# A change to a kernel

A Trainium2 kernel in raw Bass. Each change is traced through the code before it is run; then its result is given, and at the end why.

## The inputs

The reference program's inputs, by name, type and shape:

~~~text
L0_attn_x: float32 [1, 4096, 256]
L0_attn_ln_w: float32 [256]
L0_attn_ln_b: float32 [256]
L0_attn_W_in: float32 [256, 768]
L0_attn_conv_w: float32 [384, 3]
L0_attn_A: float32 [16, 16]
L0_attn_Bm: float32 [16, 384]
L0_attn_Cm: float32 [384, 16]
L0_attn_W_out: float32 [384, 256]
L0_ffn_sim_matrix: float32 [256, 16]
L0_ffn_gates: float32 [16]
L0_ffn_q_proj: float32 [16, 256, 128]
L0_ffn_k_proj: float32 [16, 256, 128]
L0_ffn_v_proj: float32 [16, 256, 128]
L0_ffn_o_proj: float32 [16, 128, 256]
L0_c: float32 [1, 256]
L0_wmod: float32 [256, 1536]
~~~

## The kernel

This version passes the check below. Parts that the changes do not touch are left out, as marked.

~~~python
from contextlib import ExitStack
import concourse.bass as bass
from concourse import mybir
F32 = mybir.dt.float32
F32R = mybir.dt.float32r
ALU = mybir.AluOpType
ACT = mybir.ActivationFunctionType
AX_X = mybir.AxisListType.X
def adaln_block_kernel(nc, x, ln_w, ln_b, w_in, conv_w, a_mat, a_mat_t, bm_t, cm_t, w_out,
                       sim, gates, q_proj, k_proj, v_proj, o_proj, cond, wmod, out):
    P = 128
    N, C = x.shape
# ... lines 13 to 19 left out
    TT = BT // P
    NB = N // BT
    NT = N // P
# ... lines 23 to 30 left out
    x2_dram = nc.dram_tensor("x2_scratch", (N, C), F32).ap()
# ... lines 32 to 35 left out
    def tok_view(ap):
        return ap.rearrange("(n p) c -> p n c", p=P)
    def upto(i, p, per, k=0):
        return i * (2 * per) + (p * per + k)
    def wait(eng, sem, value):
        if not isinstance(value, int) or value > 0:
            eng.wait_ge(sem, value)
# ... lines 43 to 51 left out
        def wait(self):
            self.eng.wait_ge(self.sem, self.base + self.n)
    def slots(eng, body):
        body(0, 0, 2)
        body(0, 1, 2)
        with eng.Fori(1, NB // 2 - 1) as i:
# ... lines 58 to 61 left out
    def following(i, p):
        return (i, 1) if p == 0 else (i + 1, 0)
# ... lines 64 to 66 left out
    with ExitStack() as whole:
# ... lines 68 to 71 left out
        def sem(name):
            return whole.enter_context(nc.semaphore(name))
# ... lines 74 to 290 left out
        def tiles(i, p, t=0, n=1):
            return bass.ds(i * (2 * TT) + p * TT + t, n)
# ... lines 293 to 298 left out
        with nc.Block() as block:
            @block.sync
            def _(sp):
                xv = tok_view(x)
# ... lines 303 to 350 left out
                def x2_store(i, p):
                    sp.wait_ge(x2_ready, upto(i, p, 1, 1))
                    sp.dma_start(tok_view(x2_dram)[:, tiles(i, p, 0, TT), :], x2).then_inc(x2_out, 16)
                def x_load(i, p):
                    sp.wait_ge(r_ready, upto(i, p, 1, 0))
                    sp.dma_start(xt, xv[:, tiles(i, p, 0, TT), :]).then_inc(x_in, 16)
# ... lines 357 to 364 left out
                def slot(i, p, ahead):
                    if ahead >= 2:
                        x_load(i + 1, p)
                    if ahead >= 1:
                        states_round(*following(i, p))
                        x2_store(*following(i, p))
# ... lines 371 to 397 left out
            def _(pool):
# ... lines 399 to 473 left out
                def slot(i, p, ahead):
                    if ahead:
                        pieces(ahead, following(i, p), (i + 1, p))
                slots(pool, slot)
            @block.scalar
            def _(act):
# ... lines 480 to 617 left out
                def slot(i, p, ahead):
                    if ahead:
                        pieces(ahead, following(i, p), (i + 1, p), lambda t: evacuate(i, p, t))
# ... lines 621 to 639 left out
            def _(dve):
# ... lines 641 to 758 left out
                def route_piece(n, i, p):
# ... lines 760 to 820 left out
                    else:
                        link.wait()
                        nc.vector.tensor_copy(w_all[:, tiles(i, p, 0, TT), :], w_cur[:, p]).then_inc(w_ready, 1)
# ... lines 824 to 935 left out
                def slot(i, p, ahead):
                    c, a = following(i, p), (i + 1, p)
# ... lines 938 to 968 left out
            def _(pe):
# ... lines 970 to 1116 left out
                def slot(i, p, ahead):
                    c, a = following(i, p), (i + 1, p)
# ... lines 1119 to 1127 left out
                                    w_part[:, k, e].rearrange("p t h -> p (t h)"),
                                    start=(k == 0 and n == 0), stop=(k == KC - 1 and n == 2))
                        ins.then_inc(moe_mm, 1)
                        if s == 4 and not (isinstance(i, int) and 2 * i + p == 0):
                            qk_transposes(*before(i, p), TT - 1)
                        if e == 4 and t:
                            qk_transposes(i, p, t - 1)
                        r = s - late(i, p)
                        if ahead:
                            if r == 0:
                                carry_piece(*c)
                            if r in SCAN_AT:
                                scan_piece(SCAN_AT[r], *c)
                            if r == PE_Y:
                                y_piece(*c, ahead)
                            if r == PE_OUT:
                                out_piece(*c)
                            if r == PE_TRANSPOSE_H2:
                                h2_transposes(*c)
                            if r == PE_LOGITS:
                                logits_piece(*c)
                        if ahead >= 2:
                            if r == PE_TRANSPOSE_N2:
                                n2_transposes(*a)
                            if PE_PROJECT <= r < PE_PROJECT + 2 * FI:
                                project(r - PE_PROJECT, *a)
                            if r == PE_BU:
                                input_term(*a)
                        if not ahead and s >= MAX_FROM and (s - MAX_FROM) % 2 == 0 and (s - MAX_FROM) // 2 < MAX_EARLY:
                            max_piece((s - MAX_FROM) // 2)
                    if ahead == 0:
                        qk_transposes(i, p, TT - 1)
                slots(pe, slot)
        one.close()
        three = whole.enter_context(ExitStack())
        sb = alloc(three)
        k_lo = sb("k_lo", [P, N], F32R)
        v_hi = sb("v_hi", [P, NT, H], F32R)
        v_lo = sb("v_lo", [P, NT, H], F32R)
        o_hi = sb("o_hi", [P, E, C], F32R)
        o_lo = sb("o_lo", [P, E, C], F32R)
        o_stage = k_t.rearrange("p (e c) -> p e c", e=E)
        PB = 3
        pf = sb("pf", [P, PB, BT])
        p_hi = sb("p_hi", [P, PB, BT], F32R)
        p_lo = sb("p_lo", [P, PB, BT], F32R)
        p_sum = carve([2, BT], at=2 * N + 2 * BT)
        ot_hi = sb("ot_hi", [P, 2, BT], F32R)
        ot_lo = sb("ot_lo", [P, 2, BT], F32R)
        neg_max = sb("neg_max", [P, TT])
        shift_diag = sb("shift_diag", [P, 2, BT], F32R)
        act_half = sb("act_half", [P, PB, 2, C])
        w_out_s = sb("w_out_s", [P, 2, TT, E])
        y = carve([2, C], at=2 * N + 4 * BT)
        yo = carve([2, C], at=2 * N + 4 * BT + 2 * C)
        act_total = carve([2, C], at=2 * N + 4 * BT + 4 * C)
        x2b = sb("x2b", [P, TT, C])
        o_in = sem("o_in")
        k_lo_ready = sem("k_lo_ready")
        v_hi_ready = sem("v_hi_ready")
        v_lo_ready = sem("v_lo_ready")
        o_hi_ready = sem("o_hi_ready")
        o_lo_ready = sem("o_lo_ready")
        q_lo_ready = sem("q_lo_ready")
        neg_max_ready = sem("neg_max_ready")
        diag_ready = sem("diag_ready")
        o_scaled = sem("o_scaled")
        act_scaled = sem("act_scaled")
        act_summed = sem("act_summed")
        s_mm = sem("s_mm")
        pf_ready = sem("pf_ready")
        p_hi_ready = sem("p_hi_ready")
        p_lo_ready = sem("p_lo_ready")
        p_summed = sem("p_summed")
        pv_mm = sem("pv_mm")
        sum_mm = sem("sum_mm")
        inv_sum_ready = sem("inv_sum_ready")
        w_out_ready = sem("w_out_ready")
        ot_hi_ready = sem("ot_hi_ready")
        ot_lo_ready = sem("ot_lo_ready")
        o_mm = sem("o_mm")
        y_acc = sem("y_acc")
        yo_ready = sem("yo_ready")
        x2_in = sem("x2_in")
        tail_scaled = sem("tail_scaled")
        tail_summed = sem("tail_summed")
        tail_acc = sem("tail_acc")
        out_done = [sem("out_done0"), sem("out_done1")]
        S_BANK, MAX_BANK, O_BANK, Y_BANK = 0, 2, 3, 5
        MAX_BANKS = (MAX_BANK, 7)
        SUM_BANK = Y_BANK
        MAX_AT, n = {}, 0
        for j in range(NT):
            MAX_AT[j] = [n + m for m in range(2 if j % 5 == 4 else 1) if n + m < NT]
            n += len(MAX_AT[j])
        MAX_DONE = max(j for j in range(NT) if MAX_AT[j]) + 1
        O_FROM = NT - 11
        LAG = 2
        PAIRS = E // 2
        assert TT * PAIRS == NT and TT * KG == NT
        TAIL_BANKS = (5, 6, 0, 1, 2, 7)
        act_part = p_sum[:, 0].rearrange("p (a c) -> p a c", a=2)
        class Split:
            def __init__(self, act_pairs):
                self.act_pairs = act_pairs
                self.act_per_tile = len(act_pairs)
                self.dve_first = min(n for n in range(PAIRS) if n not in act_pairs)
                self.adds = 2 * len(act_pairs) - 1
                self.act_per_block = TT * len(act_pairs)
                self.dve_per_block = 2 * (NT - self.act_per_block)
            def by_act(self, j):
                return j % PAIRS in self.act_pairs
            def n_act(self, j):
                return sum(self.by_act(m) for m in range(j))
            def n_dve(self, j):
                return 2 * (j - self.n_act(j))
        MAIN, TAIL = Split((1, 4, 6)), Split((0, 2, 4, 6))
        def last_user(j):
            return j - PB + 1 if j >= PB else max(m for m in range(NT) if m % PB == j) + 1 - NT
        def cycle(eng, start, body, finish):
            start()
            body(0, 0, True, False)
            body(0, 1, False, False)
            with eng.Fori(1, NB // 2 - 1) as i:
                body(i, 0, False, False)
                body(i, 1, False, False)
            body(NB // 2 - 1, 0, False, False)
            body(NB // 2 - 1, 1, False, True)
            finish()
        with nc.Block() as block:
            @block.sync
            def _(sp):
# ... lines 1260 to 1276 stand in the diff
            def _(pool):
                def add_halves(i, p, j):
                    t, m = j // PAIRS, MAIN.n_act(j)
                    first = j % PAIRS == MAIN.act_pairs[0]
                    done = upto(i, p, TT * MAIN.adds, t * MAIN.adds + 2 * (m - t * MAIN.act_per_tile) - (not first))
                    halves = [act_half[:, m % PB, n] for n in range(2)]
                    total = act_total[:, t % 2]
                    pool.wait_ge(act_scaled, upto(i, p, MAIN.act_per_block, m + 1))
                    if first:
                        wait(pool, yo_ready, upto(i, p, TT, t - 1))
                        nc.gpsimd.tensor_tensor(total, halves[0], halves[1], ALU.add).then_inc(act_summed, 1)
                    else:
                        for n in range(2):
                            pool.wait_ge(act_summed, done + n)
                            nc.gpsimd.tensor_tensor(total, total, halves[n], ALU.add).then_inc(act_summed, 1)
                def finish_tile(i, p, t):
                    pool.wait_ge(y_acc, upto(i, p, MAIN.dve_per_block, MAIN.n_dve((t + 1) * PAIRS)))
                    pool.wait_ge(act_summed, upto(i, p, TT * MAIN.adds, (t + 1) * MAIN.adds))
                    wait(pool, out_done[t % 2], upto(i, p, 16 * TT // 2, 16 * (t // 2)))
                    nc.gpsimd.tensor_tensor(yo[:, t % 2], y[:, t % 2], act_total[:, t % 2], ALU.add
                                            ).then_inc(yo_ready, 1)
                def scale_o(n):
                    if n == 0:
                        pool.wait_ge(o_in, 16)
                    pair = slice(2 * n, 2 * n + 2)
                    nc.gpsimd.tensor_tensor(o_stage[:, pair], o_stage[:, pair],
                                            modv[:, 5:6, :].to_broadcast([P, 2, C]), ALU.mult).then_inc(o_scaled, 1)
                def low_v(g):
                    pool.wait_ge(v_hi_ready, g + 1)
                    keys = slice(g * TT, (g + 1) * TT)
                    nc.gpsimd.tensor_tensor(v_lo[:, keys], v_all[:, keys], v_hi[:, keys].bitcast(F32), ALU.subtract
                                            ).then_inc(v_lo_ready, 1)
                def body(i, p, first, last):
                    if first:
                        low_v(0)
                    for j in range(NT):
                        pool.wait_ge(pf_ready, upto(i, p, NT, j + 1))
                        if j == 0:
                            wait(pool, sum_mm, upto(i, p, 1, -1))
                            apart(pool)
                            nc.gpsimd.tensor_copy(p_sum[:, p], pf[:, 0]).then_inc(p_summed, 1)
                        else:
                            pool.wait_ge(p_summed, upto(i, p, NT, j))
                            nc.gpsimd.tensor_tensor(p_sum[:, p], p_sum[:, p], pf[:, j % PB], ALU.add
                                                    ).then_inc(p_summed, 1)
                        if first and j % 2 == 1 and j // 2 < NB - 1:
                            low_v(j // 2 + 1)
                        if first and O_FROM - 1 <= j < O_FROM - 1 + E // 2:
                            scale_o(j - O_FROM + 1)
                        if not first:
                            if j >= LAG and MAIN.by_act(j - LAG):
                                add_halves(*before(i, p), j - LAG)
                            if j % PAIRS == LAG + 1 and j >= PAIRS:
                                finish_tile(*before(i, p), j // PAIRS - 1)
                    if not first:
                        for j in range(NT - LAG, NT):
                            if MAIN.by_act(j):
                                add_halves(*before(i, p), j)
                        finish_tile(*before(i, p), TT - 1)
                def finish():
                    done = 0
                    for j in range(NT):
                        if not TAIL.by_act(j):
                            continue
                        t, a = j // PAIRS, TAIL.n_act(j)
                        halves = [pf[:, a % PB, n * C:(n + 1) * C] for n in range(2)]
                        total = act_part[:, t % 2]
                        pool.wait_ge(tail_scaled, a + 1)
                        if j % PAIRS == TAIL.act_pairs[0]:
                            wait(pool, yo_ready, NT - TT + t - 1 if t >= 2 else 0)
                            nc.gpsimd.tensor_tensor(total, halves[0], halves[1], ALU.add).then_inc(tail_summed, 1)
                            done += 1
                        else:
                            for n in range(2):
                                pool.wait_ge(tail_summed, done)
                                nc.gpsimd.tensor_tensor(total, total, halves[n], ALU.add).then_inc(tail_summed, 1)
                                done += 1
                cycle(pool, lambda: None, body, finish)
            @block.scalar
            def _(act):
# ... lines 1357 to 1393 left out
                def body(i, p, first, last):
                    more = not last and not (isinstance(i, int) and i == NB // 2 - 1)
                    for j in range(NT):
# ... lines 1397 to 1404 left out
                        if not last and j == MAX_DONE + 2:
                            build_diag(*following(i, p))
                        act.wait_ge(s_mm, upto(i, p, NT, j + 1))
                        wait(act, p_summed, upto(i, p, NT, last_user(j)))
                        wait(act, p_lo_ready, upto(i, p, NT, last_user(j)))
                        wait(act, pv_mm, upto(i, p, NT, last_user(j)))
                        buf = j % PB
                        nc.scalar.activation(pf[:, buf], ps[:, S_BANK + j % 2, :], ACT.Exp, scale=SCALE
                                             ).then_inc(pf_ready, 1)
                        nc.scalar.activation(p_hi[:, buf], ps[:, S_BANK + j % 2, :], ACT.Exp, scale=SCALE
                                             ).then_inc(p_hi_ready, 1)
                        if not first and j >= LAG and MAIN.by_act(j - LAG):
                            scale_half(*before(i, p), j - LAG)
                    if not first:
                        for j in range(NT - LAG, NT):
                            if MAIN.by_act(j):
                                scale_half(*before(i, p), j)
                    if more:
                        split_q(i + 1, p)
                    act.wait_ge(pv_mm, upto(i, p, NT, NT))
                    wait(act, o_mm, upto(i, p, NT, -NT))
                    nc.scalar.copy(ot_hi[:, p], ps[:, O_BANK + p, :]).then_inc(ot_hi_ready, 1)
                def finish():
                    act.wait_ge(w_out_ready, NB)
                    act.wait_ge(p_summed, NB * NT)
                    act.wait_ge(p_lo_ready, NB * NT)
                    for j in range(NT):
                        if not TAIL.by_act(j):
                            continue
                        t, a = j // PAIRS, TAIL.n_act(j)
                        act.wait_ge(o_mm, (NB - 1) * NT + j + 1)
                        if a >= PB:
                            tile, of = divmod(a - PB, TAIL.act_per_tile)
                            act.wait_ge(tail_summed, tile * TAIL.adds + 2 * of + 1)
                        for n in range(2):
                            e = 2 * (j % PAIRS) + n
                            ins = nc.scalar.mul(pf[:, a % PB, n * C:(n + 1) * C],
                                                ps[:, TAIL_BANKS[j % len(TAIL_BANKS)], n * C:(n + 1) * C],
                                                w_out_s[:, 1, t, e:e + 1])
                        ins.then_inc(tail_scaled, 1)
                cycle(act, start, body, finish)
            @block.vector
            def _(dve):
                def split_q(i, p):
                    dve.wait_ge(q_hi_ready, upto(i, p, 1, 1))
                    nc.vector.tensor_tensor(q_lo[:, p], q_st[:, p], q_hi[:, p].bitcast(F32), ALU.subtract
                                            ).then_inc(q_lo_ready, 1)
                def low_k(g):
                    dve.wait_ge(k_hi_ready, g + 1)
                    keys = slice(g * BT, (g + 1) * BT)
                    nc.vector.tensor_tensor(k_lo[:, keys], k_t[:, keys], k_hi[:, keys].bitcast(F32), ALU.subtract
                                            ).then_inc(k_lo_ready, 1)
                def low_o(n):
                    dve.wait_ge(o_hi_ready, n + 1)
                    pair = slice(2 * n, 2 * n + 2)
                    nc.vector.tensor_tensor(o_lo[:, pair], o_stage[:, pair], o_hi[:, pair].bitcast(F32), ALU.subtract
                                            ).then_inc(o_lo_ready, 1)
                def max_piece(i, p, j):
                    dve.wait_ge(max_mm, upto(i, p, NT, j + 1))
                    t, g = divmod(j, KG)
                    nc.vector.tensor_reduce(mx[:, t, g:g + 1], ps[:, MAX_BANKS[j % 2], :], AX_X, ALU.max
                                            ).then_inc(max_red, 1)
                def max_all(i, p):
                    dve.wait_ge(max_red, upto(i, p, NT, NT))
                    wait(dve, diag_ready, upto(i, p, 1, 0))
                    nc.vector.tensor_reduce(neg_max[:], mx[:], AX_X, ALU.max, negate=True).then_inc(neg_max_ready, 1)
                def start():
                    split_q(0, 0)
                    low_k(0)
                    for t in range(TT):
                        dve.wait_ge(max_mm, NT - TT + t + 1)
                        nc.vector.tensor_reduce(mx[:, t, KG - 1:KG], ps[:, MAX_BANK + t, :], AX_X, ALU.max
                                                ).then_inc(max_red, 1)
                    max_all(0, 0)
                def low_part(i, p, j):
                    dve.wait_ge(p_hi_ready, upto(i, p, NT, j + 1))
                    wait(dve, pv_mm, upto(i, p, NT, last_user(j)))
                    nc.vector.tensor_tensor(p_lo[:, j % PB], pf[:, j % PB], p_hi[:, j % PB].bitcast(F32),
                                            ALU.subtract).then_inc(p_lo_ready, 1)
                def accumulate(i, p, j):
                    t, pair = divmod(j, PAIRS)
                    dve.wait_ge(o_mm, upto(i, p, NT, j + 1))
                    for n in range(2):
                        e = 2 * pair + n
# ... lines 1489 to 1496 stand in the diff
                            so_far = y[:, t % 2]
                        nc.vector.scalar_tensor_tensor(out=y[:, t % 2], in0=src, scalar=w, in1=so_far,
                                                       op0=ALU.mult, op1=ALU.add).then_inc(y_acc, 1)
                def low_output(i, p):
                    dve.wait_ge(ot_hi_ready, upto(i, p, 1, 1))
                    nc.vector.tensor_tensor(ot_lo[:, p], ps[:, O_BANK + p, :], ot_hi[:, p].bitcast(F32),
                                            ALU.subtract).then_inc(ot_lo_ready, 1)
                def softmax_sums(i, p):
                    dve.wait_ge(sum_mm, upto(i, p, 1, 1))
                    nc.vector.reciprocal(inv_sum[:, :, 0], ps[:, SUM_BANK, 0:TT]).then_inc(inv_sum_ready, 1)
                    dve.wait_ge(inv_sum_ready, upto(i, p, 1, 1))
                    nc.vector.tensor_tensor(w_out_s[:, p], w_all[:, tiles(i, p, 0, TT), :],
                                            inv_sum[:].to_broadcast([P, TT, E]), ALU.mult).then_inc(w_out_ready, 1)
                    dve.wait_ge(w_out_ready, upto(i, p, 1, 1))
                def body(i, p, first, last):
                    for j in range(NT + LAG):
                        if 1 <= j <= NT:
                            low_part(i, p, j - 1)
                        if not last and j < NT:
                            for n in MAX_AT[j]:
                                max_piece(*following(i, p), n)
                            if j == MAX_DONE:
                                max_all(*following(i, p))
                            if j == MAX_DONE + 1:
                                split_q(*following(i, p))
                        if first and j % 2 == 0 and j // 2 < NB - 1:
                            low_k(j // 2 + 1)
                        if first and O_FROM < j <= O_FROM + E // 2:
                            low_o(j - O_FROM - 1)
                        if not first:
                            if j == 0:
                                low_output(*before(i, p))
                            if j == 1:
                                softmax_sums(*before(i, p))
                            if j >= LAG and not MAIN.by_act(j - LAG):
                                accumulate(*before(i, p), j - LAG)
                def finish():
                    i, p = NB // 2 - 1, 1
                    low_output(i, p)
                    softmax_sums(i, p)
                    chain = 0
                    def join(t, chain):
                        dve.wait_ge(tail_summed, (t + 1) * TAIL.adds)
                        dve.wait_ge(tail_acc, chain)
                        dve.wait_ge(out_done[t % 2], 16 * ((NT - TT + t) // 2))
                        nc.vector.tensor_tensor(yo[:, t % 2], y[:, t % 2], act_part[:, t % 2], ALU.add
                                                ).then_inc(yo_ready, 1)
                    for j in range(NT):
                        if TAIL.by_act(j):
                            continue
                        t, pair = divmod(j, PAIRS)
                        dve.wait_ge(o_mm, (NB - 1) * NT + j + 1)
                        for n in range(2):
                            e = 2 * pair + n
                            src = ps[:, TAIL_BANKS[j % len(TAIL_BANKS)], n * C:(n + 1) * C]
# ... lines 1552 to 1559 stand in the diff
                                so_far = y[:, t % 2]
                            nc.vector.scalar_tensor_tensor(out=y[:, t % 2], in0=src, scalar=w, in1=so_far,
                                                           op0=ALU.mult, op1=ALU.add).then_inc(tail_acc, 1)
                            chain += 1
                        if pair == 3 and t:
                            join(t - 1, chain)
                    join(TT - 1, chain)
                cycle(dve, start, body, finish)
            @block.tensor
            def _(pe):
                def max_piece(i, p, j):
                    t, g = divmod(j, KG)
                    if j == 0:
                        pe.wait_ge(q_hi_ready, upto(i, p, 1, 1))
                    wait(pe, max_red, upto(i, p, NT, j - 1))
                    nc.tensor.matmul(ps[:, MAX_BANKS[j % 2], :], q_hi[:, p, t * P:(t + 1) * P], k_hi[:, g * BT:(g + 1) * BT],
                                     start=True, stop=True).then_inc(max_mm, 1)
                def scores(i, p, j):
                    if j == 0:
                        pe.wait_ge(q_lo_ready, upto(i, p, 1, 1))
                        pe.wait_ge(diag_ready, upto(i, p, 1, 1))
                    wait(pe, p_hi_ready, upto(i, p, NT, j - 1))
                    keys, dst = slice(j * P, (j + 1) * P), ps[:, S_BANK + j % 2, :]
                    nc.tensor.matmul(dst, k_hi[:, keys], q_hi[:, p], start=True, stop=False)
                    nc.tensor.matmul(dst, k_hi[:, keys], q_lo[:, p], start=False, stop=False)
                    nc.tensor.matmul(dst, k_lo[:, keys], q_hi[:, p], start=False, stop=False)
                    nc.tensor.matmul(dst, ones_r[:], shift_diag[:, p], start=False, stop=True).then_inc(s_mm, 1)
                def values(i, p, j):
                    if j == 0:
                        wait(pe, ot_lo_ready, upto(i, p, 1, -1))
                    pe.wait_ge(p_lo_ready, upto(i, p, NT, j + 1))
                    dst, buf = ps[:, O_BANK + p, :], j % PB
                    nc.tensor.matmul(dst, v_hi[:, j], p_hi[:, buf], start=(j == 0), stop=False)
                    nc.tensor.matmul(dst, v_lo[:, j], p_hi[:, buf], start=False, stop=False)
                    nc.tensor.matmul(dst, v_hi[:, j], p_lo[:, buf], start=False, stop=(j == NT - 1)).then_inc(pv_mm, 1)
                def bank_freed(i, p, j):
                    if MAIN.by_act(j - 2):
                        wait(pe, act_scaled, upto(i, p, MAIN.act_per_block, MAIN.n_act(j - 1) if j >= 2 else
                                                  MAIN.n_act(NT + j - 1) - MAIN.act_per_block))
                    else:
                        wait(pe, y_acc, upto(i, p, MAIN.dve_per_block, MAIN.n_dve(j - 1) if j >= 2 else
                                             MAIN.n_dve(NT + j - 1) - MAIN.dve_per_block))
                def sums(i, p):
                    pe.wait_ge(p_summed, upto(i, p, NT, NT))
                    bank_freed(i, p, 0)
                    for t in range(TT):
                        ins = nc.tensor.matmul(ps[:, SUM_BANK, t:t + 1], p_sum[:, p, t * P:(t + 1) * P],
                                               ones_f[:, 0:1], start=True, stop=True)
                    ins.then_inc(sum_mm, 1)
                def project(i, p, j, tail=False):
                    t, pair = divmod(j, PAIRS)
                    if j == 0:
                        pe.wait_ge(ot_lo_ready, upto(i, p, 1, 1))
                        pe.wait_ge(inv_sum_ready, upto(i, p, 1, 1))
                    if tail:
                        held = j - len(TAIL_BANKS) + 1
                        if held > 0:
                            wait(pe, tail_acc, TAIL.n_dve(held))
                            wait(pe, tail_scaled, TAIL.n_act(held))
                        elif j < 2:
                            bank_freed(i, p, j)
                    else:
                        bank_freed(i, p, j)
                    rows = slice(t * P, (t + 1) * P)
                    dst = ps[:, TAIL_BANKS[j % len(TAIL_BANKS)] if tail else Y_BANK + j % 2, :]
                    for n, (a, b) in enumerate(((ot_hi, o_hi), (ot_hi, o_lo), (ot_lo, o_hi))):
                        ins = nc.tensor.matmul(dst, a[:, p, rows],
                                               b[:, 2 * pair:2 * pair + 2].rearrange("p e c -> p (e c)"),
                                               start=(n == 0), stop=(n == 2))
                    ins.then_inc(o_mm, 1)
                def start():
                    pe.wait_ge(k_hi_ready, NB)
                    for t in range(TT):
                        nc.tensor.matmul(ps[:, MAX_BANK + t, :], q_hi[:, 0, t * P:(t + 1) * P], k_hi[:, N - BT:],
                                         start=True, stop=True).then_inc(max_mm, 1)
                def body(i, p, first, last):
                    for j in range(NT + LAG):
                        if first and j % TT == 0 and j < NT:
                            pe.wait_ge(k_lo_ready, j // TT + 1)
                        if first and j % TT == LAG:
# ... lines 1640 to 1642 left out
                        if not last and j < NT:
                            for n in MAX_AT[j]:
                                max_piece(*following(i, p), n)
# ... lines 1646 to 1682 left out
~~~

## The check

Each version is built for the chip and then run in the instruction-level simulator with its race detector on. The run must end, and the outputs must be finite and agree with the reference within bounds. A version can fail by a data race, a semaphore race, a deadlock, NaN or inf, wrong values, a read of memory that it has not written, or a refusal by the build. The simulator fills memory that was never written with NaN and refuses most reads of bytes that still belong to an earlier tile. The race detector takes semaphore waits and drains, with what follows from them, as order. Queue order serves between TensorE's matmuls and transposes, except in the row-tile case below; on another engine it does not order a compute instruction's write after an earlier compute instruction's read, whatever the distance. It also counts as data races, when nothing orders them, two engines on one PSUM bank and 32-partition quadrant, reads included; two matmuls from different row tiles of one tiling mode into one bank and quadrant; and two Pool instructions in which different Q7 cores both read or both write the same 16 partitions, the cores being counted from each operand's start partition. A wait on an engine's compute instruction covers its earlier compute instructions. Most reads of SBUF or PSUM bytes last written under another tensor's name are refused, padding included.

## Change 1, to the kernel above

~~~diff
--- before.py
+++ after.py
@@ -1260,17 +1260,24 @@
                 sp.wait_ge(k_lo_ready, NB)
                 sp.dma_start(o_stage, o_proj.rearrange("e h c -> h e c")).then_inc(o_in, 16)
                 ov = tok_view(out)
-                def outputs(i, p):
-                    wait(sp, yo_ready, upto(i, p, TT, 0))
-                    sp.dma_start(x2b[:], tok_view(x2_dram)[:, tiles(i, p, 0, TT), :]).then_inc(x2_in, 16)
+                x2v = tok_view(x2_dram)
+                def load_x2(i, p, t):
+                    sp.dma_start(x2b[:, t:t + 1], x2v[:, tiles(i, p, t), :]).then_inc(x2_in, 16)
+                def outputs(i, p, last=False):
                     for t in range(TT):
                         sp.wait_ge(yo_ready, upto(i, p, TT, t + 1))
                         sp.dma_start(ov[:, tiles(i, p, t), :], yo[:, t % 2:t % 2 + 1, :]).then_inc(out_done[t % 2], 16)
+                        if not last:
+                            load_x2(*following(i, p), t)
+                for t in range(TT):
+                    load_x2(0, 0, t)
                 outputs(0, 0)
                 outputs(0, 1)
-                with sp.Fori(1, NB // 2) as i:
+                with sp.Fori(1, NB // 2 - 1) as i:
                     outputs(i, 0)
                     outputs(i, 1)
+                outputs(NB // 2 - 1, 0)
+                outputs(NB // 2 - 1, 1, last=True)
                 for n in range(2):
                     sp.wait_ge(out_done[n], 16 * NB * TT // 2)
             @block.gpsimd
@@ -1489,8 +1496,7 @@
                         src, w = ps[:, Y_BANK + j % 2, n * C:(n + 1) * C], w_out_s[:, p, t, e:e + 1]
                         if pair == MAIN.dve_first and n == 0:
                             wait(dve, yo_ready, upto(i, p, TT, t - 1))
-                            if t == 0:
-                                dve.wait_ge(x2_in, upto(i, p, 16, 16))
+                            dve.wait_ge(x2_in, upto(i, p, 16 * TT, 16 * (t + 1)))
                             so_far = x2b[:, t]
                         else:
                             dve.wait_ge(y_acc, upto(i, p, MAIN.dve_per_block, MAIN.n_dve(j) + n))
@@ -1552,8 +1558,7 @@
                             w = w_out_s[:, 1, t, e:e + 1]
                             if pair == TAIL.dve_first and n == 0:
                                 dve.wait_ge(yo_ready, NT - TT + max(t - 1, 0))
-                                if t == 0:
-                                    dve.wait_ge(x2_in, 16 * NB)
+                                dve.wait_ge(x2_in, 16 * (NT - TT + t + 1))
                                 so_far = x2b[:, t]
                             else:
                                 dve.wait_ge(tail_acc, chain)
~~~

### Trace

1. The diff, hunk by hunk.
 - Hunk 1 (sync queue): one four-tile load of `x2b` per block becomes TT one-tile loads, `load_x2(i, p, t)`. Each adds 16 to `x2_in`. Block (0,0) is loaded up front. Every later block is loaded tile by tile behind the output stores of the block before it. The `Fori` bound falls by one and the last two blocks are peeled off.
 - Hunk 2 (vector, `accumulate`): the `x2_in` wait moves from t = 0 only to every t, with value `upto(i, p, 16 * TT, 16 * (t + 1))`.
 - Hunk 3 (vector, `finish`): the same wait for the last block, with value `16 * (NT - TT + t + 1)`.
 No new buffer, bank or semaphore name appears.

2. Constants. A PSUM bank holds 512 fp32 columns, and `ps[:, S_BANK + j % 2, :]` takes BT columns. `start` uses banks `MAX_BANK + t`, and `TAIL.act_pairs` names pair 6. BT = 512, TT = 4, PAIRS = 8, NT = 32, NB = 8 satisfy `TT * PAIRS == NT`. These numbers serve the hand runs; the argument below needs only TT > 1.

3. Does the loop peeling load each block exactly once? The initial loop loads block 0. `outputs(0, 0)` loads (0,1), and `outputs(0, 1)` loads `following(0, 1)` = (1,0). The loop runs i = 1..2: i = 2, p = 1 loads (3,0). `outputs(3, 0)` loads (3,1), and `outputs(3, 1, last=True)` loads nothing. Blocks 0 to 7 are each loaded once and each stored once, so no access runs out of bounds. The final `out_done` waits still total 16·8·4/2 = 256 per semaphore.

4. Are the operands legal and the shapes equal? `x2b[:, t:t + 1]` is [128, 1, C], and `x2v[:, tiles(i, p, t), :]` has n = 1 and so is [128, 1, C] too. Both sides are fp32 and the queue is sync, so there is no cast. The partition dimension leads on the SBUF side. This is the form that the store to `ov` already uses.

5. Can the prefetch overwrite a tile still being read? `load_x2(*following(i, p), t)` follows `sp.wait_ge(yo_ready, upto(i, p, TT, t + 1))`. That count comes from `finish_tile`, which waits `y_acc` at `MAIN.n_dve((t + 1) * PAIRS)`. The read of `x2b[:, t]` is the first link of that `y` chain and is therefore covered. For block 0, t = 0, the read at pair 0 precedes y_acc = 10, then yo_ready = 1, then the load. The write after read is ordered, and `y_acc` is the line that closes it.

6. Is x2_dram complete for the early loads? The load of block 0 stood at the same place before, since `wait(sp, yo_ready, upto(0, 0, TT, 0))` waits for nothing. The waits on `x2_out` are in left-out lines. Loads of later blocks still follow a `yo_ready` wait of this phase, so they come no earlier than the old block-0 load.

7. Do the totals agree, or does something hang? For block b = 2i + p, `upto(i, p, 64, 16(t + 1))` is 64b + 16(t + 1). At b = 0 the waits are 16, 32, 48, 64. At b = 3 they are 208, 224, 240, 256. In the tail they are 16·(28 + t + 1) = 464, 480, 496, 512, and 32 loads give 512. The load for (b+1, t) needs only yo_ready of block b, which is produced without any part of block b+1's `x2b`. No cycle forms.

8. Does the count 16 identify the load of tile 0? The sync queue issues this with nothing between the trips:
 `for t in range(TT): load_x2(0, 0, t)`
 Four DMAs are in flight, each with `.then_inc(x2_in, 16)` on the one semaphore. The vector engine then does `dve.wait_ge(x2_in, 16)` and reads `so_far = x2b[:, 0]`.
 The Trainium skill's DMA page says that a DMA runs on up to 16 engines that finish independently. When two DMAs in flight share a semaphore, a wait for the first's count can pass on the second's early increments. It asks for one semaphore per in-flight slot. It also says that DMAs on one issuing queue do not complete in FIFO order, so issue order gives no cover.
 By hand: 12 increments from load 0 and 4 from load 1 make 16. The wait passes while part of `x2b[:, 0]` is still the old bytes.

9. Could something else order load 0 before that read? The sync queue has no wait on `x2_in`. The next wait in the first `outputs` is on `yo_ready`, which itself comes after the vector read. `accumulate` waits on `o_mm`, `yo_ready` and `x2_in`, and only the last concerns the load. Nothing else proves that load 0 landed. For t = 1 the count 32 is likewise reachable from any mix of the four loads. Only t = 3, at 64, needs all of them.

10. Is the steady state any better? Loads of block b+1 are spaced by `yo_ready` counts of block b. Load (b+1, 1) is issued after yo_ready = 4b + 2, a count that does not depend on load (b+1, 0) having landed. Before the vector wait of 64(b+1) + 16, several of the four loads may be outstanding together. At b + 1 = 1 the wait is 80, and any 16 of the increments from loads (0,1) t = 0..2 reach it once the count is 64. So the fault recurs in every block, tail included: 480 and 496 have the same ambiguity.

11. How did the old text avoid this? One DMA per block added 16, and the next was issued only after `yo_ready` covered every tile of the block before. One increment at a time was outstanding. `out_done` is likewise kept as two semaphores, and `finish_tile` waits `out_done[t % 2]` before refilling the slot, so each has one store in flight. The change drops that property for `x2_in` alone.

12. Weighing. Coverage, shapes, counts, overwriting and progress all close. The remaining fault is the shared `x2_in`: intermediate waits of 16, 32 and 48 that increments of different, mutually unordered loads can meet. It lies in the program's order and not in one particular timing, and it is met at the first `accumulate` of block 0. The unordered read of `x2b` is its consequence and could be named a data race, but the wait is the cause. Stale or NaN values would need unlucky timing and rank lower. The forecast is a semaphore race.

Verdict before the run: it fails with a semaphore race (chance of passing: 9 in 100).

### Result

The version failed with a semaphore race.

~~~text
SemaphoreRace: DVE (I-15753) waits for semaphore $227 x2_in >= 16, which can be met by SP (I-10432) (incremented it to 16) and also by SP (I-10435) (incremented it to 64): on hardware the wait may pass after either.
~~~

## Trying a fix

Step 8 found this fault. SP I-10432 fits the load whose completion takes `x2_in` ($227) to 16, and I-10435 the fourth block-0 load, taking it to 64; DVE I-15753 waits for 16. Each `x2b` tile needs its own semaphore, in the main loop and tail alike.

~~~diff
--- before.py
+++ after.py
@@ -1209,5 +1209,5 @@
         y_acc = sem("y_acc")
         yo_ready = sem("yo_ready")
-        x2_in = sem("x2_in")
+        x2_in = [sem(f"x2_in{t}") for t in range(TT)]
         tail_scaled = sem("tail_scaled")
         tail_summed = sem("tail_summed")
@@ -1263,5 +1263,5 @@
                 x2v = tok_view(x2_dram)
                 def load_x2(i, p, t):
-                    sp.dma_start(x2b[:, t:t + 1], x2v[:, tiles(i, p, t), :]).then_inc(x2_in, 16)
+                    sp.dma_start(x2b[:, t:t + 1], x2v[:, tiles(i, p, t), :]).then_inc(x2_in[t], 16)
                 def outputs(i, p, last=False):
                     for t in range(TT):
@@ -1497,5 +1497,5 @@
                         if pair == MAIN.dve_first and n == 0:
                             wait(dve, yo_ready, upto(i, p, TT, t - 1))
-                            dve.wait_ge(x2_in, upto(i, p, 16 * TT, 16 * (t + 1)))
+                            dve.wait_ge(x2_in[t], upto(i, p, 16, 16))
                             so_far = x2b[:, t]
                         else:
@@ -1559,5 +1559,5 @@
                             if pair == TAIL.dve_first and n == 0:
                                 dve.wait_ge(yo_ready, NT - TT + max(t - 1, 0))
-                                dve.wait_ge(x2_in, 16 * (NT - TT + t + 1))
+                                dve.wait_ge(x2_in[t], 16 * NB)
                                 so_far = x2b[:, t]
                             else:
~~~

Each tile's semaphore gains 16 per block. Its next load follows `yo_ready`, hence `y_acc`, the read of `x2b[:, t]` and the wait before it, so only one load per semaphore is in flight. Block b waits for 16(b + 1), and the tail for 16 * NB = 128, the total of eight loads. Three more semaphores are needed; $227 suggests room below 256. Left-out uses of `x2_in` are unlikely. A pass is likely. Chance of passing: 93 in 100.

The patched version passed the check.

The run confirms that the patched version builds and passes the check; it was not run on a chip. The patch cures the fault: every load of `x2b` is counted by its tile's semaphore, in the main loop and the tail. It adds no wait and keeps the change's prefetch; the price is three more semaphores at TT = 4. The forecast guessed at left-out lines when it called further uses of `x2_in` unlikely.

## Why change 1 failed

The check's message and the Trainium skill's DMA page give the rule: a count that different unordered increments can meet proves no particular load. Before the change, the `yo_ready` wait ahead of each block's single load kept the increments apart.

A chip is exposed too: the page reports stale data when a later DMA's early completions fill an earlier one's count. Block 0's reads come late, so how often it would strike there is not known.

The trace in hindsight. The trace's forecast was right, and step 8 decided it. Step 9 is false in "Only t = 3, at 64, needs all of them". At t = 3 the vector engine has waited `yo_ready` only to 2, but by then sync may have issued two loads of block (0,1), after counts 1 and 2. At least six loads can feed the 64, so that wait is ambiguous as well. The same holds in the later main blocks; only the tail's 512 needs all its loads, since none follow. Step 6 leans on left-out `x2_out` lines, and step 2's sizes are inferred; an increment to 64 fits TT = 4. The passing run of the patched version supports steps 3 to 6 on the simulator, and of step 7 only that no cycle forms, since the repair replaces the counts of `x2_in`.

To carry over. When one DMA is split into several that increment the same semaphore, check for each wait whether any other load already issued, including prefetches for the next block, can supply its count. If so, give each in-flight slot its own semaphore, as the DMA page asks, or order the loads so that no other load's increment can stand in for one that the wait counts.
